# Reordering of the one-time setup: bias loads, output-weight remainder, the attention-bias projection and the hand-offs into the main pipeline

A Trainium2 kernel in raw Bass, reviewed for correctness before it was run.

## The reference

~~~python
import numpy as np
import jax
import jax.numpy as jnp
def _softmax(x, axis=-1):
    return jax.nn.softmax(x, axis=axis)
def _gelu(x):
    return jax.nn.gelu(x, approximate=True)
def _silu(x):
    return jax.nn.silu(x)
def _sigmoid(x):
    return jax.nn.sigmoid(x)
def _layernorm(x, axis=-1, eps=1e-05):
    m = jnp.mean(x, axis=axis, keepdims=True)
    v = jnp.var(x, axis=axis, keepdims=True)
    return (x - m) / jnp.sqrt(v + eps)
def _scatter_add(tgt, idx, src, axis=0):
    return tgt.at[idx].add(src)
def _segment_sum(src, seg, n):
    return jax.ops.segment_sum(src, seg, n)
kernel_name = 'mk_decoder_preln_d1_seqx_r4_5abea3'
def setup_inputs(seed: int=0):
    np.random.seed(seed)
    _w = jnp.asarray
    def _rec_inputs():
        import jax
        import jax.numpy as jnp
        _rk = jax.random.key(seed)
        x = -0.0003929 + 0.9999 * jax.random.normal(jax.random.fold_in(_rk, 1), (32, 128, 512), jnp.float32)
        _lenS = 128 - jax.random.randint(jax.random.fold_in(_rk, 7), (32,), 0, max(1, 128 // 4) + 1, jnp.int32)
        _lenS2 = 128 - jax.random.randint(jax.random.fold_in(_rk, 8), (32,), 0, max(1, 128 // 4) + 1, jnp.int32)
        _ctx_2048P = jax.random.normal(jax.random.fold_in(_rk, 11), (32, 16, 512), jnp.float32)
        _ctx_2048c = jax.random.dirichlet(jax.random.fold_in(_rk, 511), 0.3 * jnp.ones((16,), jnp.float32), (32, 128))
        _ctx_2048t = jnp.einsum('bsk,bkd->bsd', _ctx_2048c, _ctx_2048P)
        _ctx_2048t = _ctx_2048t * jax.lax.rsqrt(jnp.mean(jnp.square(_ctx_2048t)) + 1e-12) * 0.953939
        ctx_2048 = -0.000514642 + 1.00011 * (_ctx_2048t + 0.3 * jax.random.normal(jax.random.fold_in(_rk, 611), (32, 128, 512), jnp.float32))
        return (x, ctx_2048)
    x, ctx_2048 = _rec_inputs()
    def _L0_attn_setup():
        import jax, jax.numpy as jnp
        import numpy as np
        B, T, E, H = (2, 512, 512, 16)
        D = E // H
        ROPE_BASE = 10000.0
        def _rope(x):
            t, d = (x.shape[-2], x.shape[-1])
            j = jnp.arange(d // 2, dtype=x.dtype)
            thetas = ROPE_BASE ** (-2.0 * j / d)
            m = jnp.arange(1, t + 1, dtype=x.dtype)
            ang = m[:, None] * thetas[None, :]
            C = jnp.concatenate([ang, ang], axis=-1)
            x_rot = jnp.concatenate([-x[..., d // 2:], x[..., :d // 2]], axis=-1)
            return x * jnp.cos(C) + x_rot * jnp.sin(C)
        key = jax.random.key(seed)
        ks = jax.random.split(key, 9)
        s = 1.0 / np.sqrt(E)
        return {'x': jax.random.normal(ks[0], (B, T, E), jnp.float32), 'Wq': jax.random.normal(ks[1], (E, E), jnp.float32) * s, 'bq': jax.random.normal(ks[2], (E,), jnp.float32) * s, 'Wk': jax.random.normal(ks[3], (E, E), jnp.float32) * s, 'bk': jax.random.normal(ks[4], (E,), jnp.float32) * s, 'Wv': jax.random.normal(ks[5], (E, E), jnp.float32) * s, 'bv': jax.random.normal(ks[6], (E,), jnp.float32) * s, 'Wo': jax.random.normal(ks[7], (E, E), jnp.float32) * s, 'bo': jax.random.normal(ks[8], (E,), jnp.float32) * s}
    _L0_attn_all = _L0_attn_setup()
    _L0_attn_in = {k: v for k, v in _L0_attn_all.items() if k in ('Wq', 'bq', 'Wk', 'bk', 'Wv', 'bv', 'Wo', 'bo')}
    del _L0_attn_all
    def _L0_xattn_setup():
        import jax, jax.numpy as jnp
        import numpy as np
        NUM_HEADS = 16
        def _qdq(x):
            s = jnp.maximum(jnp.max(jnp.abs(x), axis=-1, keepdims=True) / 127.0, 1e-08)
            return jnp.clip(jnp.round(x / s), -127.0, 127.0) * s
        key = jax.random.key(seed)
        ks = jax.random.split(key, 8)
        B, N, M, D = (2, 1024, 128, 512)
        w_std = 0.02
        return {'x': jax.random.normal(ks[0], (B, N, D), jnp.float32), 'cond': jax.random.normal(ks[1], (B, M, D), jnp.float32), 'wq': jax.random.normal(ks[2], (D, D), jnp.float32) * w_std, 'bq': jax.random.normal(ks[3], (D,), jnp.float32) * w_std, 'wkv': jax.random.normal(ks[4], (2 * D, D), jnp.float32) * w_std, 'bkv': jax.random.normal(ks[5], (2 * D,), jnp.float32) * w_std, 'wp': jax.random.normal(ks[6], (D, D), jnp.float32) * w_std, 'bp': jax.random.normal(ks[7], (D,), jnp.float32) * w_std}
    _L0_xattn_all = _L0_xattn_setup()
    _L0_xattn_in = {k: v for k, v in _L0_xattn_all.items() if k in ('wq', 'bq', 'wkv', 'bkv', 'wp', 'bp')}
    del _L0_xattn_all
    def _L0_ffn_setup():
        import jax, jax.numpy as jnp
        import numpy as np
        B, S, H = (2, 256, 512)
        E, K, F = (64, 8, 192)
        CAP = 128
        key = jax.random.key(seed)
        k1, k2, k3, k4, k5 = jax.random.split(key, 5)
        scale_h = 1.0 / np.sqrt(H)
        scale_f = 1.0 / np.sqrt(F)
        return {'hidden_states': jax.random.normal(k1, (B, S, H), jnp.float32), 'router_w': jax.random.normal(k2, (E, H), jnp.float32) * scale_h, 'w_gate': jax.random.normal(k3, (E, H, F), jnp.float32) * scale_h, 'w_up': jax.random.normal(k4, (E, H, F), jnp.float32) * scale_h, 'w_down': jax.random.normal(k5, (E, F, H), jnp.float32) * scale_f}
    _L0_ffn_all = _L0_ffn_setup()
    _L0_ffn_in = {k: v for k, v in _L0_ffn_all.items() if k in ('router_w', 'w_gate', 'w_up', 'w_down')}
    del _L0_ffn_all
    return {'x': x, 'ctx_2048': ctx_2048, 'L0_attn_Wq': _L0_attn_in['Wq'], 'L0_attn_bq': _L0_attn_in['bq'], 'L0_attn_Wk': _L0_attn_in['Wk'], 'L0_attn_bk': _L0_attn_in['bk'], 'L0_attn_Wv': _L0_attn_in['Wv'], 'L0_attn_bv': _L0_attn_in['bv'], 'L0_attn_Wo': _L0_attn_in['Wo'], 'L0_attn_bo': _L0_attn_in['bo'], 'L0_xattn_wq': _L0_xattn_in['wq'], 'L0_xattn_bq': _L0_xattn_in['bq'], 'L0_xattn_wkv': _L0_xattn_in['wkv'], 'L0_xattn_bkv': _L0_xattn_in['bkv'], 'L0_xattn_wp': _L0_xattn_in['wp'], 'L0_xattn_bp': _L0_xattn_in['bp'], 'L0_ffn_router_w': _L0_ffn_in['router_w'], 'L0_ffn_w_gate': _L0_ffn_in['w_gate'], 'L0_ffn_w_up': _L0_ffn_in['w_up'], 'L0_ffn_w_down': _L0_ffn_in['w_down']}
def reference(x, ctx_2048, L0_attn_Wq, L0_attn_bq, L0_attn_Wk, L0_attn_bk, L0_attn_Wv, L0_attn_bv, L0_attn_Wo, L0_attn_bo, L0_xattn_wq, L0_xattn_bq, L0_xattn_wkv, L0_xattn_bkv, L0_xattn_wp, L0_xattn_bp, L0_ffn_router_w, L0_ffn_w_gate, L0_ffn_w_up, L0_ffn_w_down):
    import jax
    import jax.numpy as jnp
    def _L0_attn_ref(x, Wq, bq, Wk, bk, Wv, bv, Wo, bo):
        import jax, jax.numpy as jnp
        import numpy as np
        B, T, E, H = (2, 512, 512, 16)
        D = E // H
        ROPE_BASE = 10000.0
        def _rope(x):
            t, d = (x.shape[-2], x.shape[-1])
            j = jnp.arange(d // 2, dtype=x.dtype)
            thetas = ROPE_BASE ** (-2.0 * j / d)
            m = jnp.arange(1, t + 1, dtype=x.dtype)
            ang = m[:, None] * thetas[None, :]
            C = jnp.concatenate([ang, ang], axis=-1)
            x_rot = jnp.concatenate([-x[..., d // 2:], x[..., :d // 2]], axis=-1)
            return x * jnp.cos(C) + x_rot * jnp.sin(C)
        b, t, e = x.shape
        def proj(W, bias):
            y = jnp.einsum('bte,fe->btf', x, W) + bias
            return y.reshape(b, t, H, D).transpose(0, 2, 1, 3)
        q = _rope(proj(Wq, bq))
        k = _rope(proj(Wk, bk))
        v = proj(Wv, bv)
        scale = jnp.sqrt(jnp.asarray(D, x.dtype))
        att = jnp.einsum('bhqd,bhkd->bhqk', q, k) / scale
        causal = jnp.tril(jnp.ones((t, t), bool))
        att = jnp.where(causal, att, -jnp.inf)
        att = jax.nn.softmax(att, axis=-1)
        y = jnp.einsum('bhqk,bhkd->bhqd', att, v)
        y = y.transpose(0, 2, 1, 3).reshape(b, t, e)
        y = jnp.einsum('bte,fe->btf', y, Wo) + bo
        return y
    def _L0_xattn_ref(x, cond, wq, bq, wkv, bkv, wp, bp):
        import jax, jax.numpy as jnp
        import numpy as np
        NUM_HEADS = 16
        def _qdq(x):
            s = jnp.maximum(jnp.max(jnp.abs(x), axis=-1, keepdims=True) / 127.0, 1e-08)
            return jnp.clip(jnp.round(x / s), -127.0, 127.0) * s
        B, N, C = x.shape
        M = cond.shape[1]
        H = NUM_HEADS
        Dh = C // H
        q = _qdq(x) @ _qdq(wq).T + bq
        kv = cond @ wkv.T + bkv
        k, v = jnp.split(kv, 2, axis=-1)
        q = q.reshape(B, N, H, Dh)
        k = k.reshape(B, M, H, Dh)
        v = v.reshape(B, M, H, Dh)
        scale = 1.0 / np.sqrt(Dh)
        attn = jax.nn.softmax(jnp.einsum('bnhd,bmhd->bhnm', q, k) * scale, axis=-1)
        o = jnp.einsum('bhnm,bmhd->bnhd', attn, v).reshape(B, N, C)
        out = _qdq(o) @ _qdq(wp).T + bp
        return out
    def _L0_ffn_ref(hidden_states, router_w, w_gate, w_up, w_down):
        import jax, jax.numpy as jnp
        import numpy as np
        B, S, H = (2, 256, 512)
        E, K, F = (64, 8, 192)
        CAP = 128
        b, s, h = hidden_states.shape
        T = b * s
        xf = hidden_states.reshape(T, h)
        logits = xf @ router_w.T
        scores = jax.nn.softmax(logits.astype(jnp.float32), axis=-1)
        topk_w, topk_idx = jax.lax.top_k(scores, K)
        topk_w = topk_w / (topk_w.sum(axis=-1, keepdims=True) + 1e-20)
        slot_expert = topk_idx.reshape(-1)
        slot_token = jnp.repeat(jnp.arange(T), K)
        onehot = jax.nn.one_hot(slot_expert, E, dtype=jnp.int32)
        pos = (jnp.cumsum(onehot, axis=0) * onehot).sum(-1) - 1
        valid = pos < CAP
        dest = jnp.where(valid, slot_expert * CAP + pos, E * CAP)
        buf = jnp.zeros((E * CAP + 1, h), xf.dtype).at[dest].set(xf[slot_token])
        xb = buf[:E * CAP].reshape(E, CAP, h)
        gate = jnp.einsum('ech,ehf->ecf', xb, w_gate)
        up = jnp.einsum('ech,ehf->ecf', xb, w_up)
        hmid = jax.nn.silu(gate) * up
        yb = jnp.einsum('ecf,efh->ech', hmid, w_down).reshape(E * CAP, h)
        yb = jnp.concatenate([yb, jnp.zeros((1, h), yb.dtype)], axis=0)
        slot_out = yb[dest] * topk_w.reshape(-1)[:, None].astype(yb.dtype)
        out = jnp.zeros((T, h), yb.dtype).at[slot_token].add(slot_out)
        return out.reshape(b, s, h)
    x = x + _L0_attn_ref(_layernorm(x, axis=-1), L0_attn_Wq, L0_attn_bq, L0_attn_Wk, L0_attn_bk, L0_attn_Wv, L0_attn_bv, L0_attn_Wo, L0_attn_bo)
    x = x + _L0_xattn_ref(_layernorm(x, axis=-1), ctx_2048, L0_xattn_wq, L0_xattn_bq, L0_xattn_wkv, L0_xattn_bkv, L0_xattn_wp, L0_xattn_bp)
    x = x + _L0_ffn_ref(_layernorm(x, axis=-1), L0_ffn_router_w, L0_ffn_w_gate, L0_ffn_w_up, L0_ffn_w_down)
    return x
_drawn_inputs = setup_inputs
def setup_inputs(seed=0):
    import zlib
    import numpy as np
    out = dict(_drawn_inputs(seed))
    spreads = {}
    factors = {'L0_attn_bq': 3.982,
     'L0_attn_bk': 6.271,
     'L0_xattn_wq': 4.79,
     'L0_xattn_bq': 64.0,
     'L0_xattn_bkv': 3.452}
    for name, (base, spread) in spreads.items():
        noise = np.random.default_rng([zlib.crc32(name.encode()), seed]).standard_normal(out[name].shape)
        drawn = base * np.exp(spread * noise) if base else spread * noise
        out[name] = jnp.asarray(drawn.astype(out[name].dtype))
    for name, factor in factors.items():
        out[name] = (out[name] * factor).astype(out[name].dtype)
    return out
~~~

## The kernel before

This version passed the check below.

Parts that the change does not touch are left out, as marked.

~~~python
from contextlib import ExitStack
import numpy as np
import concourse.bass as bass
from concourse import mybir
F32 = mybir.dt.float32
F32R = mybir.dt.float32r
BF16 = mybir.dt.bfloat16
U32 = mybir.dt.uint32
ALU = mybir.AluOpType
ACT = mybir.ActivationFunctionType
AX_X = mybir.AxisListType.X
P = 128
B = 32
D = 512
KT = D // P
H = 16
DH = D // H
NG = 4
GH = H // NG
E = 64
TOPK = 8
CAP = 128
F = 192
FT = F - P
HALF = D // 2
ROW = D + 2 * E
TOKENS = B * P
SLOTS = E * CAP
NOWHERE = 2 * SLOTS
SCALE = float(DH) ** -0.5
LN_EPS = 1e-5
ROUND = 1.5 * 2.0 ** 23
QMAX = 127.0
MASKED = -1e30
N_INIT = 7
RING = 16
NROWS = 8
# ... lines 38 to 54 left out
def layer(nc, x, ctxT_in, qT_w, kT_w, vT_w, oT_w, xkT_w, xvT_w, xq_w, xp_w, biases, vb, xkb, xvb, ob, xbq, xbp, routerT,
          w_gate, w_up, w_down, cos_t, sin_t, ident_f, causal, prior, slot0, out):
    routed = nc.dram_tensor("routed", (SLOTS, ROW), F32).ap()
    st = ExitStack()
    def sb(name, shape, dt=F32):
        return st.enter_context(nc.sbuf_tensor(name, shape, dt))
    def sem(name):
        return st.enter_context(nc.semaphore(name))
    with st:
        bank = st.enter_context(nc.psum_tensor("bank", [P, 8, 512], F32))
# ... lines 65 to 112 left out
        W = {}
        with ExitStack() as attention_only:
            def early(name, shape, dt=F32):
                return attention_only.enter_context(nc.sbuf_tensor(name, shape, dt))
# ... lines 117 to 150 left out
        SMALL_AT = [0]
# ... lines 152 to 204 left out
        s_vspread, s_att = sem("value_bias_spread"), sem("attention_bias")
        weights_in = (("q", qT_w), ("k", kT_w), ("v", vT_w), ("xk", xkT_w), ("xv", xvT_w), ("o", oT_w))
        STAGE = [probs, probsT] + [t[:, :].rearrange("p (g n) -> p g n", g=KT) for t in (wide_a, wide_b)]
        N_CONST = 12
# ... lines 209 to 217 left out
        gated = [xn[:, 0:F], xn2[:, 0:F]]
        hidden = [x3T[:, 0:2 * P], xatt[:, 0:2 * P]]
        hiddenT_hi = [sb(f"hiddenT_hi{k}", [P, 2 * P], F32R) for k in range(2)]
        hiddenT_lo = [sb(f"hiddenT_lo{k}", [P, 2 * P], F32R) for k in range(2)]
        whole = [t[:, :, :].rearrange("p t n -> p (t n)") for t in (xT_hi, xT_lo, attT_hi, attT_lo, cT_hi, cT_lo)]
        dn_hi = [(whole[2 * k], whole[4][:, k * HALF:(k + 1) * HALF]) for k in range(2)]
        dn_lo = [(whole[2 * k + 1], whole[5][:, k * HALF:(k + 1) * HALF]) for k in range(2)]
# ... lines 225 to 254 left out
        def _(sp):
            matrices_in = weights_in + (("xq", xq_w), ("xp", xp_w))
            def stage_weights(n):
                until(sp, s_lo_dve, n - len(STAGE) + 1)
                sp.dma_start(STAGE[n % 4][:, :, :],
                             matrices_in[n][1].rearrange("(t p) n -> p t n", p=P)).then_inc(s_wload[n % 4], 16)
            def load_biases():
                for k, dst in enumerate((x1, x2)):
                    sp.dma_start(dst[:, :], biases[k:k + 1].to_broadcast([P, D])).then_inc(s_bias, 16)
            def load_constants():
# ... lines 265 to 274 left out
                sp.dma_start(xv_bias[:, :], xvb.unsqueeze(0).to_broadcast([P, D])).then_inc(s_const, 16)
                sp.dma_start(xatt[:, :], ob.unsqueeze(0).to_broadcast([P, D])).then_inc(s_const, 16)
                sp.dma_start(xp_bias[:, :], xbp.unsqueeze(0).to_broadcast([P, D])).then_inc(s_const, 16)
                sp.dma_start(router_w[:, :, :], routerT.rearrange("(t p) e -> p t e", p=P)).then_inc(s_const, 16)
# ... lines 279 to 282 left out
            def tile(m):
                return m - 1 if isinstance(m, int) else sp.snap(m - 1)
            def store_x2(m):
                reached(sp, d_x2, m, 2, 2)
                sp.dma_start(out[tile(m)], x2[:, :]).then_inc(s_x2_stored, 16)
            def load_x(m):
                reached(sp, d_ln["self"], m - 1, 7, 7)
                sp.dma_start(x_in[:, :], x[tile(m)]).then_inc(s_x_in, 16)
            def load_context(m):
                reached(sp, g_cT, m - 1, 2, 2)
                sp.dma_start(ctx_sb[:, :].rearrange("p (t n) -> p t n", t=KT),
                             ctxT_in[tile(m)].rearrange("(t p) n -> p t n", p=P)).then_inc(s_ctx, 16)
            def load_residual(m):
                reached(sp, d_x1, m - 1, 1, 1)
                sp.dma_start(x_res[:, :], x[tile(m)]).then_inc(s_x_res, 16)
            def body(cur, quarters=()):
                if has(cur - 5):
                    store_x2(cur - 5)
                if has(cur):
                    load_x(cur)
                if has(cur - 2):
                    load_context(cur - 2)
                if has(cur - 2):
                    load_residual(cur - 2)
                for quarter in quarters:
                    fill(quarter)
            sp.dma_start(idf[:, :], ident_f).then_inc(s_ident, 16)
            body(1)
            stage_weights(0)
            stage_weights(1)
            load_biases()
            stage_weights(2)
            stage_weights(3)
            load_constants()
            body(2)
            for n in range(len(STAGE), len(matrices_in)):
                stage_weights(n)
            sp.wait_ge(s_init2, 2)
            fill(0)
            sp.dma_start(out[B], empty_row[:, 0:D]).then_inc(s_filled, 16)
            body(3, (1, 2))
            body(4, (3,))
            for cur in range(5, 7):
                body(cur)
            with sp.Fori(7, B + 1) as cur:
                body(cur)
            for cur in range(B + 1, B + 6):
                body(cur)
                if cur == B + 2:
                    for projected in (p_q, p_k, p_v, p_xk, p_o):
                        sp.wait_ge(projected, 3 * B)
                    for k in range(2):
                        load_weights(k, k)
                if cur == B + 4:
                    for k in range(2, 8):
                        load_weights(k, k)
                    sp.wait_ge(p_xv, 3 * B)
                    for k in range(8, 10):
                        load_weights(k, k)
                    sp.wait_ge(p_xpv, 4 * B)
                    sp.wait_ge(g_res, B)
                    for k in range(10, 14):
                        load_weights(k, k)
            sp.wait_ge(p_xp, B)
            sp.wait_ge(d_x2, 2 * B)
            for k in range(14, RING):
# ... lines 349 to 368 left out
        def _(pe):
# ... lines 370 to 373 left out
            def turn_bf16(b, src, done):
                for t in range(KT):
                    last = pe.transpose(bank_bf16(b)[:, t * P:(t + 1) * P], src[:, t * P:(t + 1) * P], idb[:, :])
                last.then_inc(done, 1)
            def project(b, hi, lo, name, piece, first, last):
                w_hi, w_lo = W[name]
                steps = []
# ... lines 381 to 385 left out
                for k, (lhsT, rhs) in enumerate(steps):
                    done = pe.matmul(bank[:, b, :], lhsT, rhs, start=first and k == 0,
                                     stop=last and k == len(steps) - 1)
                return done
            def project_int8(b, src, w, done):
# ... lines 391 to 393 left out
            def scores(banks, q, keys, masked, done):
                if masked:
                    for b in banks:
                        pe.matmul(bank[:, b, :], idb[:, :], mask_add[:, :].unsqueeze(1).to_broadcast([P, GH, P]),
                                  start=True, stop=False)
                for i in range(NG):
                    for j, b in enumerate(banks):
# ... lines 401 to 420 left out
            def count_positions(b):
                pe.matmul(bank[:, b, E:2 * E], before[:, :], chosen[:, :], start=True, stop=False)
                pe.matmul(bank[:, b, E:2 * E], ones_b[:, :], chosen_before[:, :], start=False,
                          stop=True).then_inc(p_pos, 1)
            def turn_keys(m):
# ... lines 426 to 462 left out
            def cross_values_b(m):
                reached(pe, e_xkT, m, 1, 1)
                project(0, cT_hi, cT_lo, "xv", 1, True, False).then_inc(p_xv, 1)
            def turn_quantised_x(m):
                reached(pe, d_q8, m, 5, 5)
                turn_bf16(5, xq8, p_q8T)
            def cross_values_c(m):
                project(0, cT_hi, cT_lo, "xv", 2, False, False).then_inc(p_xv, 1)
            def cross_values_a(m):
                project(0, cT_hi, cT_lo, "xv", 0, False, True).then_inc(p_xv, 1)
            def queries_a(m):
                reached(pe, a_xT, m, 1, 1)
                reached(pe, d_xatt, m - 3, 2, 2)
                project(4, xT_hi, xT_lo, "q", 0, True, False).then_inc(p_q, 1)
            def keys_a(m):
                reached(pe, a_q8T, m - 2, 1, 1)
                project(5, xT_hi, xT_lo, "k", 0, True, False).then_inc(p_k, 1)
            def turn_probs_1(m):
                reached(pe, d_norm, m, 8, 2)
# ... lines 482 to 487 left out
            def queries_b(m):
                project(4, xT_hi, xT_lo, "q", 1, False, False).then_inc(p_q, 1)
            def turn_quantised_o(m):
                reached(pe, d_o8, m, 5, 5)
                reached(pe, a_exp, m + 2, 4, 3)
                turn_bf16(2, xo8, p_o8T)
            def keys_b(m):
                project(5, xT_hi, xT_lo, "k", 1, False, False).then_inc(p_k, 1)
            def turn_cross_queries(m):
                reached(pe, a_cq, m, 1, 1)
# ... lines 498 to 510 left out
            def queries_c(m):
                if isinstance(m, int):
                    reached(pe, d_xT, m, 1, 1)
                project(4, xT_hi, xT_lo, "q", 2, False, True).then_inc(p_q, 1)
            def cross_scores(m):
                reached(pe, e_cqT, m, 1, 1)
# ... lines 517 to 525 left out
            def keys_c(m):
                project(5, xT_hi, xT_lo, "k", 2, False, True).then_inc(p_k, 1)
            def weigh_3(m):
                reached(pe, a_pT, m, 4, 4)
# ... lines 530 to 534 left out
            def values_a(m):
                project(6, xT_hi, xT_lo, "v", 0, True, False).then_inc(p_v, 1)
            def values_b(m):
                project(6, xT_hi, xT_lo, "v", 1, False, False).then_inc(p_v, 1)
            def output_b(m):
                reached(pe, a_aT, m, 1, 1)
                project(2, attT_hi, attT_lo, "o", 1, True, False).then_inc(p_o, 1)
            def values_c(m):
                project(6, xT_hi, xT_lo, "v", 2, False, True).then_inc(p_v, 1)
            def output_a(m):
                project(2, attT_hi, attT_lo, "o", 0, False, False).then_inc(p_o, 1)
            def turn_normed(m):
                reached(pe, d_aT, m + 2, 1, 1)
                reached(pe, a_normed, m, 1, 1)
                turn(3, row_of(m)[:, 0:D], p_x3T)
            def output_c(m):
                if isinstance(m, int):
                    reached(pe, d_aT, m, 1, 1)
                project(2, attT_hi, attT_lo, "o", 2, False, True).then_inc(p_o, 1)
            def turn_cross_probs_1(m):
                if isinstance(m, int):
# ... lines 556 to 565 left out
            def cross_keys_a(m):
                reached(pe, g_cT, m, 2, 1)
                project(7, cT_hi, cT_lo, "xk", 0, True, False).then_inc(p_xk, 1)
            def turn_cross_probs_0(m):
                reached(pe, d_x1, m + 1, 1, 1)
# ... lines 571 to 574 left out
            def cross_keys_c(m):
                reached(pe, g_cT, m, 2, 2)
                project(7, cT_hi, cT_lo, "xk", 2, False, False).then_inc(p_xk, 1)
            def cross_keys_b(m):
                project(7, cT_hi, cT_lo, "xk", 1, False, True).then_inc(p_xk, 1)
            def body(cur):
                if has(cur - 2):
# ... lines 582 to 649 left out
                    values_a(cur - 1)
                if has(cur - 1):
                    values_b(cur - 1)
                if has(cur - 2):
                    output_b(cur - 2)
                if has(cur - 1):
                    values_c(cur - 1)
                if has(cur - 2):
                    output_a(cur - 2)
                if has(cur - 4):
                    turn_normed(cur - 4)
                if has(cur - 2):
                    output_c(cur - 2)
                if has(cur - 3):
                    turn_cross_probs_1(cur - 3)
                if has(cur - 4):
                    logits(cur - 4)
                if has(cur - 3):
                    turn_cross_probs_2(cur - 3)
                if has(cur - 2):
                    cross_keys_a(cur - 2)
                if has(cur - 3):
                    turn_cross_probs_0(cur - 3)
                if has(cur - 3):
                    turn_cross_probs_3(cur - 3)
                if has(cur - 2):
                    cross_keys_c(cur - 2)
                if has(cur - 2):
                    cross_keys_b(cur - 2)
            def turn_quantised_weights():
                for n, staged in enumerate((roped[:, :], packed[:, :])):
                    pe.wait_ge(s_wprep, n + 1)
                    if n == 1:
                        pe.wait_ge(s_wTr, 1)
                    src = staged.bitcast(BF16).rearrange("p (g n) -> p g n", g=KT)
                    for t in range(KT):
                        for g in range(KT):
                            last = pe.transpose(bank_bf16(t)[:, g * P:(g + 1) * P],
                                                src[:, g, t * P:(t + 1) * P], idb[:, :])
                    last.then_inc(s_wT, 1)
                pe.wait_ge(s_wprep, 3)
                for g in range(KT):
                    last = pe.matmul(bank[:, 7, g * P:(g + 1) * P], ones_f[:, :], xn2[:, g * P:(g + 1) * P],
                                     start=True, stop=True)
                last.then_inc(s_wT, 1)
                pe.wait_ge(s_lo_dve, len(weights_in))
                pe.wait_ge(s_wTr, 3)
                pe.wait_ge(s_vspread, 1)
                project(0, attT_hi, attT_lo, "o", 0, True, False)
                project(0, attT_hi, attT_lo, "o", 1, False, False)
                project(0, attT_hi, attT_lo, "o", 2, False, True).then_inc(s_wT, 1)
            pe.wait_ge(s_ident, 16)
            body(1)
            pe.wait_ge(s_lo_dve, 3)
            pe.wait_ge(s_init, N_INIT)
            body(2)
            turn_quantised_weights()
            pe.wait_ge(s_const, 16 * N_CONST)
            pe.wait_ge(s_att, 1)
            for cur in range(3, 7):
                body(cur)
            with pe.Fori(7, B + 1) as cur:
                body(cur)
            for cur in range(B + 1, B + 6):
                body(cur)
            def turn_rows(n, k, use):
                until(pe, s_rows[k % NROWS], use * 32)
                until(pe, m_xTc, n - 2)
                for t in range(KT):
                    last = pe.transpose(bank[:, k % 2, t * P:(t + 1) * P], rows[k % NROWS][:, t:D:KT], idf[:, :])
                last.then_inc(m_xT, 1)
            def gate_up(n, k, use):
                until(pe, m_xTc, n)
                until(pe, s_ring[k], use * 96)
                until(pe, m_h, n - 2)
                for t in range(KT):
                    last = pe.matmul(bank[:, 2 + k % 2, 0:2 * F], rowsT[k % 2][:, t * P:(t + 1) * P],
                                     w_gu[k][:, :, t, :], start=(t == 0), stop=(t == KT - 1))
                last.then_inc(m_gu, 1)
            def down(n, k):
                until(pe, m_hTc, n)
                until(pe, m_dlo, n)
                until(pe, m_y, nth(n - 2, 2, 2))
                parts = ((hiddenT_hi, dn_hi), (hiddenT_hi, dn_lo), (hiddenT_lo, dn_hi))
                for c in range(2):
                    cols = slice(c * HALF, (c + 1) * HALF)
                    for part, (lhsT, rhs) in enumerate(parts):
                        pe.matmul(bank[:, half_bank(c, k), cols], lhsT[k % 2][:, 0:P], rhs[k % 2][0][:, cols],
                                  start=(part == 0), stop=False)
                for c in range(2):
                    own, cols = slice(c * FT, (c + 1) * FT), slice(c * HALF, (c + 1) * HALF)
                    for part, (lhsT, rhs) in enumerate(parts):
                        last = pe.matmul(bank[:, half_bank(c, k), cols], lhsT[k % 2][own, P:2 * P],
                                         rhs[k % 2][1][own, :], start=False, stop=(part == 2))
                last.then_inc(m_down, 1)
            def turn_hidden(n, k):
# ... lines 746 to 770 left out
        def _(act):
# ... lines 772 to 878 left out
            def att_hi(m):
                reached(act, p_pv, m, 4, 4)
                copy(flat(attT_hi), bank[:, 3, :], a_aT)
            def body(cur):
                if has(cur - 4):
# ... lines 884 to 921 left out
                    exp_2(cur - 2)
                if has(cur - 2):
                    exp_0(cur - 2)
                if has(cur - 2):
                    copy_probs_1(cur - 2)
                if has(cur - 3):
                    scale_cross_queries(cur - 3)
                if has(cur - 4):
                    copy_quantised_o(cur - 4)
                if has(cur - 2):
                    exp_3(cur - 2)
                if has(cur - 3):
                    finish_cross_queries(cur - 3)
                if has(cur - 2):
                    copy_probs_2(cur - 2)
                if has(cur - 2):
                    copy_probs_0(cur - 2)
                if has(cur - 2):
                    copy_probs_3(cur - 2)
                if has(cur - 3):
                    cross_exp_0(cur - 3)
                if has(cur - 2):
                    att_hi(cur - 2)
            body(1)
            for n, (name, _) in enumerate(weights_in):
                act.wait_ge(s_wload[n % 4], 16 * (n // 4 + 1))
                act.activation(W[name][0][:, :, :], STAGE[n % 4][:, :, :], ACT.Copy).then_inc(s_hi, 1)
                if n == 3:
                    body(2)
            for n, dst in enumerate((xq_wT, xp_wT)):
                act.wait_ge(s_wT, n + 1)
                for t in range(KT):
                    last = act.activation(dst[:, t, :], bank_bf16(t), ACT.Copy)
                last.then_inc(s_wTr, 1)
            act.wait_ge(s_wT, 3)
            act.activation(xp_row[:, :], bank[:, 7, :], ACT.Copy).then_inc(s_wTr, 1)
            act.wait_ge(s_const, 16 * N_CONST)
            act.wait_ge(s_wprep, 4)
            act.wait_ge(s_init, N_INIT)
            act.wait_ge(s_wT, 4)
            for cur in range(3, 7):
                body(cur)
            with act.Fori(7, B + 1) as cur:
                body(cur)
            for cur in range(B + 1, B + 6):
                body(cur)
            def copy_rows(n, k):
                until(act, m_xT, n)
                until(act, m_gu, n - 2)
                copy(rowsT[k % 2][:, :], bank[:, k % 2, :], m_xTc)
            def silu(n, k):
                until(act, m_gu, n)
                until(act, m_h, n - 2)
                act.activation(gated[k % 2], bank[:, 2 + k % 2, 0:F], ACT.Silu).then_inc(m_silu, 1)
            def down_hi(n, k, use):
                until(act, s_ring[k], use * 96)
                until(act, m_down, n - 2)
                for u in range(2):
                    last = act.activation(dn_hi[k % 2][u], w_dn[k][:, dn_in[u]], ACT.Copy)
                last.then_inc(m_dhi, 1)
            def hidden_hi(n, k):
                until(act, m_hT, n)
                copy(hiddenT_hi[k % 2][:, :], bank[:, 4 + k % 2, 0:2 * P], m_hThi)
            def step(n, k, j):
                if not isinstance(n, int) or n >= 3:
                    silu(n - 2, (k - 2) % RING)
                    down_hi(n - 2, (k - 2) % RING, j + 1 if k >= 2 else j)
                copy_rows(n, k)
                if not isinstance(n, int) or n >= 3:
                    hidden_hi(n - 2, (k - 2) % RING)
# ... lines 992 to 1001 left out
        def _(dve):
            def norm_start(kind, src, m):
# ... lines 1004 to 1008 left out
                until(dve, s, nth(m, 7, 2))
                dve.tensor_scalar(c["v"], c["mv"][:, 1:2], LN_EPS, None, ALU.add).then_inc(s, 1)
            def norm_scale(kind, m):
                s, c = d_ln[kind], ln[kind]
                dve.tensor_scalar(c["t"], c["v"], c["r0"], c["r0"], ALU.mult, ALU.mult).then_inc(s, 1)
                until(dve, s, nth(m, 7, 4))
                dve.tensor_scalar(c["u"], c["t"], -0.5, 1.5, ALU.mult, ALU.add).then_inc(s, 1)
                until(dve, s, nth(m, 7, 5))
                dve.tensor_tensor(c["r"], c["u"], c["r0"], ALU.mult).then_inc(s, 1)
# ... lines 1018 to 1037 left out
            def average(b, m):
                by_group = xatt[:, :].rearrange("p (i j d) -> p j i d", i=NG, j=GH)
                dve.reciprocal(xsums, xsums).then_inc(d_xatt, 1)
                until(dve, d_xatt, nth(m, 2, 1))
# ... lines 1042 to 1044 left out
            def rotate_pairs(b, m):
# ... lines 1046 to 1058 left out
                until(dve, d_rope, nth(m, 5, 2))
                dve.tensor_tensor(rot, rot, turned_bias[:, :], ALU.add).then_inc(d_rope, 1)
                until(dve, d_rope, nth(m, 5, 4))
                dve.tensor_tensor(roped[:, :], roped[:, :], rot, ALU.add).then_inc(d_rope, 1)
            def second_sum_of(b, m):
                dve.scalar_tensor_tensor(out=x2[:, :], in0=bank[:, b, :], scalar=o_s, in1=xp_row[:, :],
                                         op0=ALU.mult, op1=ALU.mult).then_inc(d_x2, 1)
                until(dve, d_x2, nth(m, 2, 1))
                dve.tensor_tensor(x2[:, :], x2[:, :], x1_bias, ALU.add).then_inc(d_x2, 1)
            def choose(m):
                s = d_r1
# ... lines 1070 to 1077 left out
                until(dve, s, nth(m, 11, 5))
                dve.tensor_scalar(t_den, t_sum, e_rs, 1e-20, ALU.mult, ALU.add).then_inc(s, 1)
                dve.tensor_scalar(m01, left, 0.0, None, ALU.is_lt).then_inc(s, 1)
                until(dve, s, nth(m, 11, 7))
# ... lines 1082 to 1085 left out
            def slot_numbers(b, m):
# ... lines 1087 to 1090 left out
                dve.scalar_tensor_tensor(out=at, in0=bank[:, b, E:2 * E], scalar=-1.0, in1=slot_base[:, :],
                                         op0=ALU.mult, op1=ALU.add).then_inc(s, 1)
                until(dve, s, nth(m, 6, 2))
                dve.tensor_tensor(key, ok, at, ALU.mult).then_inc(s, 1)
# ... lines 1095 to 1097 left out
                until(dve, s, nth(m, 6, 4))
                dve.tensor_scalar(slots_of(m)[:, :], key8, -1.0, float(NOWHERE), ALU.mult, ALU.add).then_inc(s, 1)
                dve.tensor_tensor(chosen_before[:, :], chosen_before[:, :], chosen[:, :], ALU.add).then_inc(s, 1)
            def self_rsqrt(m):
                reached(dve, g_pow["self"], m, 1, 1)
                norm_scale("self", m)
            def round_o(m):
                reached(dve, d_o8, m, 5, 3)
                dve.tensor_scalar(xo_tmp, xatt[:, :], o_rs, ROUND, ALU.mult, ALU.add).then_inc(d_o8, 1)
            def quantise_o(m):
                reached(dve, d_o8, m, 5, 4)
                dve.tensor_scalar(xo8[:, :], xo_tmp, ROUND, None, ALU.subtract).then_inc(d_o8, 1)
            def copy_cross_values(m):
                reached(dve, p_xv, m, 3, 3)
                dve.tensor_tensor(xv_sb[:, :], bank[:, 0, :], xv_bias[:, :], ALU.add).then_inc(e_xv, 1)
            def max_3(m):
                if isinstance(m, int):
# ... lines 1115 to 1160 left out
            def first_sum(m):
# ... lines 1162 to 1164 left out
                reached(dve, g_x1b, m - 1, 1, 1)
                dve.tensor_tensor(x1[:, :], bank[:, 2, :], x_res[:, :], ALU.add).then_inc(d_x1, 1)
            def router_max(m):
                reached(dve, p_log, m, 1, 1)
# ... lines 1169 to 1196 left out
            def round_x(m):
                reached(dve, d_q8, m, 5, 3)
                dve.tensor_scalar(xq_tmp, xn2[:, :], x_rs, ROUND, ALU.mult, ALU.add).then_inc(d_q8, 1)
            def quantise_x(m):
                reached(dve, d_q8, m, 5, 4)
# ... lines 1202 to 1220 left out
            def scale_o(m):
                reached(dve, d_xatt, m, 2, 2)
                quantise_scale(xatt[:, :], o_amax, o_s, o_rs, d_o8, m)
            def body(cur):
                if has(cur - 1):
# ... lines 1226 to 1285 left out
                    max_1(cur - 2)
                if has(cur - 4):
                    cross_average(cur - 4)
                if has(cur - 1):
                    x_lo(cur - 1)
                if has(cur - 2):
                    max_2(cur - 2)
                if has(cur - 2):
                    max_0(cur - 2)
                if has(cur - 2):
                    norm_probs_1(cur - 2)
                if has(cur - 4):
                    scale_o(cur - 4)
            chain = [0]
            def chained(instruction):
                chain[0] += 1
                instruction.then_inc(d_wchain, 1)
                dve.wait_ge(d_wchain, chain[0])
            def weights_lo(n):
                hi, lo = W[weights_in[n][0]]
                dve.wait_ge(s_hi, n + 1)
                dve.tensor_tensor(lo[:, :, :], STAGE[n % 4][:, :, :], hi[:, :, :].bitcast(F32),
                                  ALU.subtract).then_inc(s_lo_dve, 1)
            body(1)
            weights_lo(0)
            weights_lo(1)
            weights_lo(2)
            weights_lo(3)
            body(2)
            weights_lo(4)
            weights_lo(5)
            dve.wait_ge(s_ident, 16)
            dve.wait_ge(s_const, 16 * N_CONST)
            dve.wait_ge(s_bias, 32)
            for k, raw in enumerate((x1, x2)):
                b, t, r = (a.rearrange("p (h d) -> p h d", d=DH)
                           for a in (raw[:, :], xn2[:, :], turned_bias[:, k * D:(k + 1) * D]))
                hd = DH // 2
                dve.tensor_tensor(r, b, cos_sb[:, :].unsqueeze(1).to_broadcast([P, H, DH]), ALU.mult)
                dve.tensor_tensor(t[:, :, 0:hd], b[:, :, hd:DH], sin_sb[:, 0:hd].unsqueeze(1).to_broadcast([P, H, hd]), ALU.mult)
                chained(dve.tensor_tensor(t[:, :, hd:DH], b[:, :, 0:hd],
                                          sin_sb[:, hd:DH].unsqueeze(1).to_broadcast([P, H, hd]), ALU.mult))
                chained(dve.tensor_tensor(r, r, t, ALU.add))
            spread_v = v_bias[:, :].unsqueeze(2).to_broadcast([P, KT, P])
            chained(dve.tensor_copy(attT_hi[:, :, :], spread_v))
            dve.tensor_tensor(attT_lo[:, :, :], spread_v, attT_hi[:, :, :].bitcast(F32),
                              ALU.subtract).then_inc(s_vspread, 1)
            dve.wait_ge(s_init, N_INIT)
            for n, (src, dst, ws) in enumerate(((STAGE[2], roped[:, :], xq_ws), (STAGE[3], packed, xp_ws))):
                whole = dst[:, :].bitcast(BF16).rearrange("p (g n) -> p g n", g=KT)
                am = rstep[:, 0:KT]
                rs = rstep[:, KT:2 * KT]
                dve.wait_ge(s_wload[2 + n], 32)
                chained(dve.tensor_reduce(am, src[:, :, :], AX_X, ALU.max, apply_absolute_value=True))
                chained(dve.tensor_scalar(ws[:, :], am, 1.0 / QMAX, 1e-8, ALU.mult, ALU.max))
                chained(dve.reciprocal(rs, ws[:, :]))
                for g in range(KT):
                    last = dve.tensor_scalar(src[:, g, :], src[:, g, :], rs[:, g:g + 1], ROUND, ALU.mult, ALU.add)
                chained(last)
                dve.tensor_scalar(whole, src[:, :, :], ROUND, None, ALU.subtract).then_inc(s_wprep, 1)
            for g in range(KT):
                last = dve.tensor_scalar(xn2[:, g * P:(g + 1) * P], idf[:, :], xp_ws[:, g:g + 1], None, ALU.mult)
            last.then_inc(s_wprep, 1)
            dve.tensor_scalar(xq_ws[:, :], xq_ws[:, :], SCALE, None, ALU.mult)
            dve.tensor_scalar(xq_bs[:, :], xq_bs[:, :], SCALE, None, ALU.mult).then_inc(s_wprep, 1)
            dve.wait_ge(s_wprep, 4)
            dve.wait_ge(s_wT, 4)
            dve.tensor_tensor(att_bias[:, :], bank[:, 0, :], xatt[:, :], ALU.add).then_inc(s_att, 1)
            for cur in range(3, 7):
                body(cur)
            with dve.Fori(7, B + 1) as cur:
                body(cur)
            for cur in range(B + 1, B + 6):
                body(cur)
            def multiply(n, k):
                until(dve, m_silu, n)
                until(dve, m_hT, n - 2)
                dve.tensor_tensor(hidden[k % 2][:, 0:F], bank[:, 2 + k % 2, F:2 * F], gated[k % 2], ALU.mult)
                dve.tensor_tensor(hidden[k % 2][:, F:2 * P], bank[:, 2 + k % 2, F + P:2 * F], gated[k % 2][:, P:F],
                                  ALU.mult).then_inc(m_h, 1)
            def scale_output(n, k, use):
                for half_ in range(2):
                    until(dve, s_added[half_], (n - 2) * 16)
                until(dve, s_rows[k % NROWS], use * 32)
                for half_ in range(2):
                    last = dve.tensor_scalar(place_of[k % 2][:, half_:half_ + 1], pair[k % NROWS][:, 0:1], 2.0, float(half_),
                                             ALU.mult, ALU.add)
                last.then_inc(m_y, 1)
                until(dve, m_down, n)
                for c in range(2):
                    cols = slice(c * HALF, (c + 1) * HALF)
                    last = dve.tensor_scalar(scaled_y[k % 2][:, cols], bank[:, half_bank(c, k), cols], share[k % NROWS], None,
                                             ALU.mult)
                last.then_inc(m_y, 1)
            def lo_parts(n, k):
                until(dve, m_dhi, n)
                until(dve, m_down, n - 2)
                for u in range(2):
# ... lines 1384 to 1406 left out
        def _(pool):
# ... lines 1408 to 1416 left out
            def bias_first_sum(m):
                pool.tensor_tensor(x1_bias, x1[:, :], xp_bias[:, :], ALU.add).then_inc(g_x1b, 1)
            def ctx_lo(m):
                reached(pool, g_cT, m, 2, 1)
                pool.tensor_tensor(flat(cT_lo), ctx_sb[:, :], flat(cT_hi).bitcast(F32), ALU.subtract).then_inc(g_cT, 1)
            def number_tokens(m):
# ... lines 1423 to 1425 left out
                apart(pool)
                pool.tensor_scalar(row_of(m)[:, D:ROW:2], row_of(m)[:, D:ROW:2], float(ahead * P), None, ALU.add).then_inc(g_tok, 1)
            def cross_power(m):
                reached(pool, d_ln["cross"], m, 7, 3)
# ... lines 1430 to 1433 left out
            def scatter(m):
                reached(pool, d_r2, m, 6, 6)
                apart(pool)
                for k in range(TOPK):
                    pool.indirect_dma_start(routed, bass.IndirectOffsetOnAxis(ap=slots_of(m)[:, k:k + 1], axis=0), row_of(m)[:, :], None,
                                            bounds_check=SLOTS - 1,
                                            oob_is_err=False).then_inc(s_scatter_spare if spare(m) else s_scatter, 16)
            def ffn_power(m):
                reached(pool, d_ln["ffn"], m, 7, 3)
                rsqrt("ffn")
            def bias_residual(m):
                reached(pool, s_x_res, m, 16, 16)
                pool.tensor_tensor(x_res[:, :], x_res[:, :], att_bias[:, :], ALU.add).then_inc(g_res, 1)
            def body(cur):
                if has(cur - 3):
# ... lines 1449 to 1481 left out
            pool.wait_ge(s_init2, 3)
            pool.wait_ge(s_att, 1)
            for cur in range(3, 7):
                body(cur)
# ... lines 1486 to 1493 left out
            def add_output(n, k):
                until(pool, m_y, nth(n, 2, 2))
                for half_ in range(2):
                    until(pool, s_added[half_], (n - 1) * 16)
                    apart(pool)
                    pool.indirect_dma_start(out.rearrange("b p (h c) -> (b p h) c", h=2),
                                            bass.IndirectOffsetOnAxis(ap=place_of[k % 2][:, half_:half_ + 1], axis=0),
                                            scaled_y[k % 2][:, half_ * (D // 2):(half_ + 1) * (D // 2)], None,
                                            bounds_check=2 * (TOKENS + P) - 1, oob_is_err=True,
                                            compute_op=ALU.add).then_inc(s_added[half_], 16)
            for k in range(RING):
                add_output(k + 1, k)
# ... lines 1506 to 1510 left out
def tables():
# ... lines 1512 to 1515 left out
    return {
# ... lines 1517 to 1521 left out
        "slot0": np.tile(np.float32(NOWHERE) - CAP * np.arange(E, dtype=np.float32), (P, 1)).astype(np.float32),
    }
def kernel(**inputs):
# ... lines 1525 to 1542 left out
    args = {k: nc.dram_tensor(f"in_{k}", v.shape, mybir.dt.from_np(v.dtype), kind="ExternalInput").ap()
            for k, v in arrays.items()}
    out = nc.dram_tensor("out", (B + 1, P, D), F32, kind="ExternalOutput").ap()
# ... lines 1546 to 1549 left out
~~~

## The change

The setup between tile bodies 2 and 3 is rearranged to shorten its critical path. The value bias is projected through the output weights first, into bank 7, so that the projection overlaps the int8 quantisation of the cross-attention weights on the vector engine and `att_bias` is ready earlier. The query and key bias loads move behind the second tile load, and the last weight remainder moves behind the bias rotation. The `s_wT` thresholds are renumbered for the new order, and the tensor engine's `s_wTr` wait, which protects the PSUM banks, moves to just before body 3.

~~~diff
--- before.py
+++ after.py
@@ -309,13 +309,13 @@
             sp.dma_start(idf[:, :], ident_f).then_inc(s_ident, 16)
             body(1)
             stage_weights(0)
             stage_weights(1)
-            load_biases()
             stage_weights(2)
             stage_weights(3)
             load_constants()
             body(2)
+            load_biases()
             for n in range(len(STAGE), len(matrices_in)):
                 stage_weights(n)
             sp.wait_ge(s_init2, 2)
             fill(0)
@@ -676,8 +676,13 @@
                     cross_keys_c(cur - 2)
                 if has(cur - 2):
                     cross_keys_b(cur - 2)
             def turn_quantised_weights():
+                pe.wait_ge(s_lo_dve, len(weights_in))
+                pe.wait_ge(s_vspread, 1)
+                project(7, attT_hi, attT_lo, "o", 0, True, False)
+                project(7, attT_hi, attT_lo, "o", 1, False, False)
+                project(7, attT_hi, attT_lo, "o", 2, False, True).then_inc(s_wT, 1)
                 for n, staged in enumerate((roped[:, :], packed[:, :])):
                     pe.wait_ge(s_wprep, n + 1)
                     if n == 1:
                         pe.wait_ge(s_wTr, 1)
@@ -687,26 +692,21 @@
                             last = pe.transpose(bank_bf16(t)[:, g * P:(g + 1) * P],
                                                 src[:, g, t * P:(t + 1) * P], idb[:, :])
                     last.then_inc(s_wT, 1)
                 pe.wait_ge(s_wprep, 3)
+                pe.wait_ge(s_att, 1)
                 for g in range(KT):
                     last = pe.matmul(bank[:, 7, g * P:(g + 1) * P], ones_f[:, :], xn2[:, g * P:(g + 1) * P],
                                      start=True, stop=True)
                 last.then_inc(s_wT, 1)
-                pe.wait_ge(s_lo_dve, len(weights_in))
-                pe.wait_ge(s_wTr, 3)
-                pe.wait_ge(s_vspread, 1)
-                project(0, attT_hi, attT_lo, "o", 0, True, False)
-                project(0, attT_hi, attT_lo, "o", 1, False, False)
-                project(0, attT_hi, attT_lo, "o", 2, False, True).then_inc(s_wT, 1)
             pe.wait_ge(s_ident, 16)
             body(1)
             pe.wait_ge(s_lo_dve, 3)
             pe.wait_ge(s_init, N_INIT)
             body(2)
             turn_quantised_weights()
             pe.wait_ge(s_const, 16 * N_CONST)
-            pe.wait_ge(s_att, 1)
+            pe.wait_ge(s_wTr, 3)
             for cur in range(3, 7):
                 body(cur)
             with pe.Fori(7, B + 1) as cur:
                 body(cur)
@@ -948,18 +948,17 @@
                 act.activation(W[name][0][:, :, :], STAGE[n % 4][:, :, :], ACT.Copy).then_inc(s_hi, 1)
                 if n == 3:
                     body(2)
             for n, dst in enumerate((xq_wT, xp_wT)):
-                act.wait_ge(s_wT, n + 1)
+                act.wait_ge(s_wT, n + 2)
                 for t in range(KT):
                     last = act.activation(dst[:, t, :], bank_bf16(t), ACT.Copy)
                 last.then_inc(s_wTr, 1)
-            act.wait_ge(s_wT, 3)
+            act.wait_ge(s_wT, 4)
             act.activation(xp_row[:, :], bank[:, 7, :], ACT.Copy).then_inc(s_wTr, 1)
             act.wait_ge(s_const, 16 * N_CONST)
             act.wait_ge(s_wprep, 4)
             act.wait_ge(s_init, N_INIT)
-            act.wait_ge(s_wT, 4)
             for cur in range(3, 7):
                 body(cur)
             with act.Fori(7, B + 1) as cur:
                 body(cur)
@@ -1312,9 +1311,8 @@
             weights_lo(2)
             weights_lo(3)
             body(2)
             weights_lo(4)
-            weights_lo(5)
             dve.wait_ge(s_ident, 16)
             dve.wait_ge(s_const, 16 * N_CONST)
             dve.wait_ge(s_bias, 32)
             for k, raw in enumerate((x1, x2)):
@@ -1325,8 +1323,9 @@
                 dve.tensor_tensor(t[:, :, 0:hd], b[:, :, hd:DH], sin_sb[:, 0:hd].unsqueeze(1).to_broadcast([P, H, hd]), ALU.mult)
                 chained(dve.tensor_tensor(t[:, :, hd:DH], b[:, :, 0:hd],
                                           sin_sb[:, hd:DH].unsqueeze(1).to_broadcast([P, H, hd]), ALU.mult))
                 chained(dve.tensor_tensor(r, r, t, ALU.add))
+            weights_lo(5)
             spread_v = v_bias[:, :].unsqueeze(2).to_broadcast([P, KT, P])
             chained(dve.tensor_copy(attT_hi[:, :, :], spread_v))
             dve.tensor_tensor(attT_lo[:, :, :], spread_v, attT_hi[:, :, :].bitcast(F32),
                               ALU.subtract).then_inc(s_vspread, 1)
@@ -1342,16 +1341,16 @@
                 for g in range(KT):
                     last = dve.tensor_scalar(src[:, g, :], src[:, g, :], rs[:, g:g + 1], ROUND, ALU.mult, ALU.add)
                 chained(last)
                 dve.tensor_scalar(whole, src[:, :, :], ROUND, None, ALU.subtract).then_inc(s_wprep, 1)
+            dve.wait_ge(s_wT, 1)
+            dve.tensor_tensor(att_bias[:, :], bank[:, 7, :], xatt[:, :], ALU.add).then_inc(s_att, 1)
             for g in range(KT):
                 last = dve.tensor_scalar(xn2[:, g * P:(g + 1) * P], idf[:, :], xp_ws[:, g:g + 1], None, ALU.mult)
             last.then_inc(s_wprep, 1)
             dve.tensor_scalar(xq_ws[:, :], xq_ws[:, :], SCALE, None, ALU.mult)
             dve.tensor_scalar(xq_bs[:, :], xq_bs[:, :], SCALE, None, ALU.mult).then_inc(s_wprep, 1)
             dve.wait_ge(s_wprep, 4)
-            dve.wait_ge(s_wT, 4)
-            dve.tensor_tensor(att_bias[:, :], bank[:, 0, :], xatt[:, :], ALU.add).then_inc(s_att, 1)
             for cur in range(3, 7):
                 body(cur)
             with dve.Fori(7, B + 1) as cur:
                 body(cur)
~~~

## The check

The check is the build for the chip, then a run in the instruction-level simulator with its race detector on. The run must end, and the outputs must be finite and agree with the reference within bounds. The ways it can end:

A. it passes
B. a data race: two accesses to the same memory (SBUF, PSUM or DRAM) that nothing orders, a PSUM bank conflict among them
C. a semaphore race: a wait that different increments can meet, or an increment or clear that is not ordered with a wait and can change what the wait sees
D. deadlock or hang: instructions wait on each other for ever, whether the build finds the cycle, the simulator stops, or the run times out
E. NaN or inf turns up in an output or on the way
F. wrong values: finite, but they differ from the reference by more than the check allows
G. a read of memory that was never written or still holds another tile's data, or an access out of bounds
H. the build refuses the kernel: no space, an operand or instruction that the hardware rules do not allow, or a check of the builder such as low-precision accumulation
I. the chip stops the program with an error

## The review, before the run

**Counts on `s_wT`.** Only PE increments it. The order is now 1 = output projection, 2 = turn of `roped`, 3 = turn of `packed`, 4 = ones-matmul. ACT waits `n + 2` for the two turns and 4 for `xp_row`. DVE waits 1 before reading bank 7. These thresholds match.

**Deadlock.** PE's first step needs `s_lo_dve` at 6 and `s_vspread` at 1.
- DVE reaches both after `s_bias` 32, `s_const` and `s_hi` 6.
- SP issues `load_biases` after `body(2)`, whose `load_x(2)` needs only the self layernorm of tile 1.
- ACT reaches `s_hi` 6 without waiting for `weights_lo(5)`.
- PE's `s_att` wait needs DVE past `s_wT` 1 and both quantisations. DVE does not wait for the later turns there, so there is no cycle.

**Bank 7.**
- PE writes the projection, and DVE reads it after `s_wT` 1.
- PE overwrites it after `pe.wait_ge(s_att, 1)`, and ACT reads that after `s_wT` 4.
- PE body 3 follows `pe.wait_ge(s_wTr, 3)`. Safe.

**Banks 0 to 3.** The second turn waits for `s_wTr` 1, and body 3 waits for `s_wTr` 3. Safe.

**`attT_hi`, `attT_lo`, `probsT`.** The next ACT writers run in ACT body 3, after `s_wT` 4. That covers the projection, and through PE's `s_lo_dve` wait it covers `weights_lo(5)` as well. Safe.

**`x1`, `x2`.** The bias DMAs land before `dve.wait_ge(s_bias, 32)`. Both count into one semaphore, and the wait is for the full total. Safe.

**`roped`, the least trusted place.** DVE writes the quantised `xq` weights into it (`s_wprep` 1). PE then reads it with sixteen transposes and signals `s_wT` 2. The next writer is DVE `rotate_pairs`, which ends in `dve.tensor_tensor(roped[:, :], roped[:, :], rot, ALU.add)`.

The old code had `dve.wait_ge(s_wT, 4)` before body 3, so every setup read by PE was finished before any DVE body write. That line is gone. DVE now enters body 3 having waited only for `s_wT` 1, which is the projection and precedes the `roped` turn, and for its own `s_wprep` 4.

Something inside body 3 could still order the two.
- `rotate_pairs` for tile 1 cannot run in DVE body 2, because `turned_bias` is computed after it. It must precede `max_1(cur - 2)` in body 3, since those scores need the rotated queries and keys.
- Its inputs are the tile 1 projections, which PE finishes in body 2 (`values_a(cur - 1)` and its neighbours), before `turn_quantised_weights`. Waits on `p_q` and `p_k` therefore give no edge after the transposes.
- A reuse wait on tile 0 is empty.
- `self_rsqrt(2)` waits on Pool, and Pool's `s_att` now comes from DVE before `s_wT` 2 is required.
- `x_lo(2)`, which needs PE body 3, comes after `max_1`.

No visible edge runs from the transposes of `roped` to its overwrite. By time, the `xp` quantisation probably lets the transposes finish first, but no semaphore says so, and a race detector follows semaphores.

**`packed`, `xn2`.** `xn2` lost the same protection, and so did `packed` if its next writer is DVE. `xn2` is likely rewritten only once tile 1's first sum exists, after PE body 3, so it looks closed. The next writer of `packed` is not shown. Pool's body 3 also used to inherit `s_wT` 4 through `s_att` and no longer does.

**Numerics.** The same three product pieces go into the projection, with start on the first and stop on the last. `xatt` still holds `ob` when `att_bias` is formed. No change in values is expected if the order holds.

**Build.** No new shapes, dtypes or allocations.

Chances: A 0.19, B 0.70, C 0.02, D 0.03, E 0.01, F 0.03, G 0.01, H 0.005, I 0.005.

Forecast: B

## The result

The version failed with a data race.

~~~text
RaceCondition: Single-core race (core 0)
WRITE(roped) without proper synchronization with prior op READ(roped) which is PE instruction #53, but this WRITE is only synchronized with PE instructions through #52.
Prior Instruction I-948 :  PE Matmult wait:S[weight_steps]>=1 out=[dt.bfloat16@bank_set:[[8192, 128], [1, 128]]] in=[dt.bfloat16@idb_set:[[128, 128], [1, 128]], dt.bfloat16@roped_set:[[2048, 128], [1, 128]]] start_tensor_calc=True stop_tensor_calc=True is_transpose=True tile_size=(128, 128) tile_position=(0, 0) 
Current Instruction I-5280 : DVE TensorTensor out=[dt.float32@roped_set:[[1024, 128], [1, 1024]]] in=[dt.float32@bank_set+2048:[[4096, 128], [1, 1024]], dt.float32@cos_sb_set:[[32, 128], [0, 32], [1, 32]]] op=AluOpType.mult  update:S[dve_rope]++1
~~~

## The repair

A later version passed the same check. Against the failing version:

~~~diff
--- before.py
+++ after.py
@@ -1344,18 +1344,19 @@
                 dve.tensor_scalar(whole, src[:, :, :], ROUND, None, ALU.subtract).then_inc(s_wprep, 1)
             dve.wait_ge(s_wT, 1)
             dve.tensor_tensor(att_bias[:, :], bank[:, 7, :], xatt[:, :], ALU.add).then_inc(s_att, 1)
             for g in range(KT):
                 last = dve.tensor_scalar(xn2[:, g * P:(g + 1) * P], idf[:, :], xp_ws[:, g:g + 1], None, ALU.mult)
             last.then_inc(s_wprep, 1)
             dve.tensor_scalar(xq_ws[:, :], xq_ws[:, :], SCALE, None, ALU.mult)
             dve.tensor_scalar(xq_bs[:, :], xq_bs[:, :], SCALE, None, ALU.mult).then_inc(s_wprep, 1)
             dve.wait_ge(s_wprep, 4)
+            dve.wait_ge(s_wT, 4)
             for cur in range(3, 7):
                 body(cur)
             with dve.Fori(7, B + 1) as cur:
                 body(cur)
             for cur in range(B + 1, B + 6):
                 body(cur)
             def multiply(n, k):
                 until(dve, m_silu, n)
                 until(dve, m_hT, n - 2)
~~~

## Why

**The lines that cause it.** In the passing version the vector engine ended its setup with `dve.wait_ge(s_wT, 4)` and the `att_bias` add, and then entered `for cur in range(3, 7)`. That wait did at least two jobs. It ordered the read of the projected bias, and it kept every vector write of body 3 and later behind all four tensor-engine setup steps.

The change moved the projection to the front of `turn_quantised_weights`, so its increment is now the first on `s_wT`. The read of the bias moved up with `dve.wait_ge(s_wT, 1)`, which is enough for that read. The old wait was deleted, and the second job went with it.

**The order of events.**
1. The vector engine writes the quantised cross-query weights into `roped` and raises `s_wprep` to 1.
2. The tensor engine finishes the projection, raising `s_wT` to 1. It then passes `pe.wait_ge(s_wprep, n + 1)` with n = 0 and issues sixteen transposes out of `roped`. Only the last of them raises `s_wT` to 2.
3. The vector engine passes its wait for 1, adds `att_bias`, fills `xn2` with scaled identities, scales `xq_ws` and `xq_bs`, waits only on its own `s_wprep` 4, and enters the bodies.
4. There it overwrites `roped` with the products that become the rotated queries and keys.

**The message agrees.** The prior instruction is a transpose that waits for `S[weight_steps]>=1`, reads `roped_set` at its start and writes `bank_set` at its start. That is the first transpose, t = 0 and g = 0, of the first turn.

The write reads `bank_set+2048`. With 512 elements per bank, 2048 is bank 4, where `project(4, xT_hi, xT_lo, "q", ...)` puts the queries; the 1024 elements it reads run on through bank 5, where the keys are. It multiplies by `cos_sb` and updates `dve_rope`. It is therefore an early product in `rotate_pairs`, in lines left out above.

The write is ordered through tensor instruction #52, while the read is #53. The instruction directly before the first transpose is the last matmul of the projection, the one that carries `s_wT` 1. This fits a vector engine whose latest tensor-engine knowledge is that increment. The full count up to 52 cannot be made from the printed lines.

**The repair.** It is one line: `dve.wait_ge(s_wT, 4)` after `dve.wait_ge(s_wprep, 4)` and before body 3. The fourth increment sits on the last ones-matmul, which the tensor engine issues after both turns. The Trainium skill, in "TensorE: Matmul & The Clock Gate", says matmuls start and complete in program order, so that increment covers every transpose before it. This is a real ordering edge, so it cures the race and does not merely quiet the detector.

It brings no cycle. The tensor engine's fourth step needs `s_wprep` 3, `s_att` 1 and, through ACT, `s_wTr` 1. The vector engine gives its increments before the new wait, and ACT's follows its wait for `s_wT` 2, which the tensor engine raises before its second turn.

**Lines that have nothing to do with it.** The later version keeps the moved `load_biases`, the moved `weights_lo(5)`, the projection in bank 7, ACT's renumbered thresholds and the tensor engine's `pe.wait_ge(s_wTr, 3)`. It passes with all of them.

**Not settled.** For `roped` alone a wait for 2 should be enough (not run). The message names only `roped`. Whether `packed` (read until `s_wT` 3) or `xn2` (read until 4) would also have been reported is not shown. The repaired wait covers both.

## On a chip

It could do harm: no semaphore would hold the vector write back until the transposes are done, and a late transpose would carry bits of the new query and key products, read as bf16, into `xq_wT` in place of quantised weights, with wrong cross-attention weights for every tile and nothing in the code to report it. The Trainium skill's "Trainium Architecture — The Big Picture" calls unsynchronised concurrent access by independent engines a real hazard. The vector engine still does several operations between `s_wT` 1 and this write, so the transposes may well finish first in practice; no timing is shown.

## The review in hindsight

The review named the fault, the buffer and the letter. The deciding step was to ask what else the deleted line had protected: "The old code had `dve.wait_ge(s_wT, 4)` before body 3, so every setup read by PE was finished before any DVE body write."

It then looked for a replacement edge into `rotate_pairs` and found none. `p_q` and `p_k` are raised before the transposes, a reuse wait on tile 0 would be empty, and `s_wT` 1 belongs to the projection. The message says the same in the checker's terms, with the write ordered through #52 and the read at #53.

The review named `rotate_pairs` as the writer and quoted its closing add. The checker stopped at an earlier product into the same buffer, the one with `cos_sb`, which is in lines left out above. The missing edge is the same. The review was also right not to let the likely timing close the question. Its suspicion about `packed` was neither confirmed nor refuted.

## What to carry to other kernels

When a wait is lowered, moved or deleted because its nearest reader no longer needs it, list everything after the old position that relied on it, above all later writes into buffers that another engine was still reading. When steps on a counting semaphore are reordered, work out anew what each threshold covers: here `s_wT` 1 came to mark the end of the projection, before any transpose of `roped`. A staging buffer borrowed from the main pipeline needs an edge from its last setup read to its first pipeline write, and likely timing is no such edge.
